# A change to a kernel

A Trainium2 kernel in raw Bass. Each change is traced through the code before it is run; then its result is given, and at the end why.

## The inputs

From the reference program:

~~~python
kernel_name = 'mk_decoder_postln_d1_seqx_r4_14c534'
~~~

The reference program's inputs, by name, type and shape:

~~~text
x: float32 [4, 512, 256]
ctx_1024: float32 [4, 512, 256]
L0_attn_Wq: float32 [256, 128]
L0_attn_Wk: float32 [256, 128]
L0_attn_Wg1: float32 [256, 16]
L0_attn_Wg2: float32 [16, 128]
L0_attn_Wv: float32 [256, 256]
L0_attn_Wg: float32 [256, 256]
L0_attn_bg: float32 [256]
L0_attn_Wo: float32 [256, 256]
L0_xattn_W_q: float32 [256, 256]
L0_xattn_W_k: float32 [256, 256]
L0_xattn_W_v: float32 [256, 256]
L0_xattn_W_o: float32 [256, 256]
L0_xattn_b_o: float32 [256]
L0_ffn_W_r: float32 [256, 256]
L0_ffn_W_k: float32 [256, 256]
L0_ffn_W_v: float32 [256, 256]
L0_ffn_mu_r: float32 [256]
L0_ffn_mu_k: float32 [256]
~~~

## The kernel

This version passes the check below. Parts that the changes do not touch are left out, as marked.

~~~python
from contextlib import ExitStack
import concourse.bass as bass
from concourse import mybir
ALU = mybir.AluOpType
ACT = mybir.ActivationFunctionType
F32 = mybir.dt.float32
BF16 = mybir.dt.bfloat16
AX = mybir.AxisListType
P = 128
B, S, D = 4, 512, 256
H = 16
DK, DV = 8, 16
HD = 16
ND = D // P
NT = S // P
NG = H // 4
EPS = 1e-5
LAG = 5
SLOTS_K = [0, 0, 1, 1, 0, 2]
SLOTS_Q = [0, 1, 0, 1, 2, 0]
VQ = 4
VE = DV // VQ
VR = 2 * VE
NS = 16 * len(SLOTS_K)
NR = NS + 3
STEPS = range(-2, B + 2)
def stages(s):
    return [x if 0 <= x < B else None for x in (s + 2, s + 1, s, s - 1, s - 2)]
SIDE_USES = {
# ... lines 30 to 33 left out
    (4, 0): ("t0", "f", 0), (4, 1): ("t1", "f", 2), (4, 2): ("gy0", "o", 1), (4, 3): ("gy1", "o", 0),
    (5, 3): ("r0", "f", 1), (6, 0): ("gt0", "o", 0), (6, 1): ("gt1", "o", 2), (6, 2): ("r1", "f", 1),
    (7, 0): ("Q0", "o", 2), (7, 1): ("Q1", "o", 0), (8, 1): ("f0", "f", 0), (8, 3): ("f1", "f", 1),
    (11, 3): ("w0", "f", 1), (12, 3): ("w1", "f", 1),
}
def gate_slot(r):
    return 10 if r >= 2 else 9
def scan_slot(s):
    return 5 if s == -1 else 8
def scan_bank(s, name):
    return 7 if s < 0 else 0
MAXIMA = {}
for _which, _slot, _quarters, _heads in (("b", 0, 10 * NT, range(LAG, H)), ("o", 10, 5 * NT, range(LAG))):
    _tiles = [(_h, _i) for _h in _heads for _i in range(NT)]
    for _q in range(_quarters):
        MAXIMA[_slot + _q // NT, _q % NT] = [(_which, *_tile) for _tile in _tiles[
            _q * len(_tiles) // _quarters:(_q + 1) * len(_tiles) // _quarters]]
PARTS = {(2, 3): ("b", 1), (6, 2): ("b", 2), (10, 1): ("b", 3), (14, 0): ("o", 0)}
ROWS = {(3, 2): ("b", 1), (6, 3): ("b", 2), (10, 3): ("b", 3), (14, 3): ("o", 0)}
def number_uses():
    uses, signals, at = {}, {}, {}
    def use(name, batch, bank):
        if batch is None:
            return
        uses[bank] = uses.get(bank, 0) + 1
        if name not in ("o0", "o1"):
            signals[bank] = signals.get(bank, 0) + 1
        at[name, batch] = (bank, uses[bank], signals.get(bank, 0))
    for s in STEPS:
        stage = dict(zip("robfe", stages(s)))
        r = stage["r"]
        for n in range(H):
            for i in range(NT):
                slot = n - scan_slot(s)
                if (slot, i) in ((1, 1), (5, 1)):
                    use(f"o{slot // 4}", stage["r"], scan_bank(s, "o"))
                if r is not None and n == gate_slot(r) and i % 2 == 1:
                    use(f"gz{i // 2}", r, 1)
                if (n, i) in SIDE_USES:
                    name, which, bank = SIDE_USES[n, i]
                    use(name, stage[which], bank)
                for which, h, tile in MAXIMA.get((n, i), []):
                    use(f"m{h}.{tile}", stage[which], 3 + tile % 2)
                if (n, i) in ROWS:
                    which, g = ROWS[n, i]
                    use(f"mr{g}", stage[which], 3)
                use(f"s{n}.{i}", stage["b"], 5 + i % 2)
                if n % 4 == 1 and i == 0:
                    use(f"pv{n // 4}", stage["b"], 7)
    return at
USES = number_uses()
BANK = {name: use[0] for (name, _), use in USES.items()}
FIRST = 1
def count(per, b, n):
    return b * per + (n + FIRST)
def build(nc, t):
    ctx = ExitStack()
    with ctx:
        def sb(name, shape, dt=F32):
            return ctx.enter_context(nc.sbuf_tensor(name, shape, dt))
        counting = []
        def sem(name):
            counting.append(ctx.enter_context(nc.semaphore(name)))
            return counting[-1]
        banks = [ctx.enter_context(nc.psum_tensor(f"bank{i}", [P, 512], F32)) for i in range(8)]
# ... lines 99 to 130 left out
        kT = sb("kT", [P, S])
        kg1 = sb("kg1", [16, S])
        VB = sb("VB", [P, VR, S])
        kz = sb("kz", [P, 3, S])
        ab = sb("ab", [P, 3, S])
        U = sb("U", [P, 2, S])
        St = sb("St", [P, 2, S])
# ... lines 138 to 147 left out
        KS = sb("KS", [NR, H, S], BF16)
        QS = sb("QS", [NR, H, S], BF16)
        Vs = sb("Vs", [P, NT, H, 32])
        MX = sb("MX", [P, H * NT])
        MR = sb("MR", [P, 2, 16])
        MP = sb("MP", [P, 8, 16], BF16)
        mrow = sb("mrow", [48, P], BF16)
        PT = sb("PT", [P, 2, NT, S])
        den = sb("den", [P, S])
        OT = sb("OT", [P, NG, S])
# ... lines 158 to 164 left out
        y3 = rl
        st = [sb(f"st{n}", [P, NT, 6]) for n in range(3)]
        mv = [sb(f"mv{n}", [P, NT, 2]) for n in range(3)]
        rs = [sb(f"rs{n}", [P, NT]) for n in range(3)]
        w_in = ctx.enter_context(nc.semaphore("w_in"))
        w2_in = ctx.enter_context(nc.semaphore("w2_in"))
        cst = ctx.enter_context(nc.semaphore("cst"))
        ks_set = ctx.enter_context(nc.semaphore("ks_set"))
        xT_in = sem("xT_in"); xt_in = sem("xt_in"); cT_in = sem("cT_in")
        v_32 = sem("v_32"); v_out = sem("v_out"); u_done = sem("u_done")
        v_in = [sem(f"v_in{q}") for q in range(VQ)]
        kz_abs = sem("kz_abs"); kz_exp = sem("kz_exp"); kz_ln = sem("kz_ln")
        kz_ls = sem("kz_ls"); decay = sem("decay")
        z_abs = sem("z_abs"); z_exp = sem("z_exp"); z_ln = sem("z_ln"); z_ls = sem("z_ls"); z_sig = sem("z_sig")
        gate_z = sem("gate_z")
        s_done = sem("s_done"); p_done = sem("p_done"); r_done = sem("r_done")
        o_sq = sem("o_sq"); o_rs = sem("o_rs"); o_gate = sem("o_gate"); gated = sem("gated")
        st_done = [sem(f"st{n}_done") for n in range(3)]
        mv_done = [sem(f"mv{n}_done") for n in range(3)]
        ve_done = [sem(f"ve{n}_done") for n in range(3)]
        rs_done = [sem(f"rs{n}_done") for n in range(3)]
        x1_done = sem("x1_done"); x1b_done = sem("x1b_done")
# ... lines 187 to 191 left out
        pv_done = sem("pv_done"); d_sh = sem("d_sh"); d_ln = sem("d_ln"); d_inv = sem("d_inv"); normal = sem("normal")
# ... lines 193 to 199 left out
        W_ALL = 16 * len(loads)
        W2_ALL = 16 * (len(loads2) + 1)
        CST = 8
        out_v = t["out"].rearrange("b (t p) d -> b p t d", p=P)
        xtok_v = t["x"].rearrange("b (t p) d -> b p t d", p=P)
        def full_of(name, b):
            bank, _, signal = USES.get((name, b), (0, 0, 0))
            return full[bank], signal + FIRST
        def free_for(name, b):
            bank, use, _ = USES[name, b]
            return free[bank], use - 1 + FIRST
        def read(name, b):
            bank, use, _ = USES[name, b]
            return free[bank], use + FIRST
        def bank_of(name, b):
            return BANK[name] if b is None else USES[name, b][0]
        def filled(name, b=None):
            return full[bank_of(name, b)]
        def emptied(name, b=None):
            return free[bank_of(name, b)]
        def bank(name, b=None):
            return banks[bank_of(name, b)]
        def tokens(name):
            return bank(name)[:, :].rearrange("p (t n) -> p t n", t=2)
        def values_in(queue, r, q):
            heads = t["v_rows"][r].rearrange("t (h q e) n -> q (t h) (e n)", q=VQ, e=VE)
            at = VE * (q % 2)
            queue.dma_start(VB[:, at:at + VE, :], heads[q].unsqueeze(1).broadcast_to([H, DK, VE * S])).then_inc(v_in[q], 16)
        block = ctx.enter_context(nc.Block())
        @block.sync
        def _(sp):
            sp.dma_start(xT[:, :, :], t["xT"][0]).then_inc(xT_in, 16)
            for dst, name in loads:
                sp.dma_start(dst[tuple(slice(None) for _ in dst.shape)], t[name]).then_inc(w_in, 16)
# ... lines 234 to 257 left out
            for s in STEPS:
# ... lines 259 to 263 left out
                    sp.wait_ge(*full_of("V1", b))
                    sp.dma_start(cT[:, :, :], t["cT"][o]).then_inc(cT_in, 16)
                if e is not None:
                    sp.wait_ge(x3_done, count(NT, e, NT))
                    sp.dma_start(out_v[e], y3[:, :, :]).then_inc(o_out, 16)
                if r is not None:
                    sp.wait_ge(v_32, count(ND, r, ND))
                    sp.dma_start(t["v_rows"][r].rearrange("t p n -> p t n"), full32[:, :, :]).then_inc(v_out, 16)
                    sp.wait_ge(v_out, count(16, r, 16))
                    sp.wait_ge(u_done, count(DV, r, 0))
                    for q in range(2):
                        values_in(sp, r, q)
                if o is not None:
                    for p, part in enumerate((K_hi, K_mid, K_lo)):
                        sp.wait_ge(part, count(1, o, 1))
                        sp.dma_start(t["k_parts"][o, p].rearrange("t p n -> p t n"), parts[:, p, :, :]).then_inc(K_out, 16)
                    keys_in(o, 0)
                    if o + 1 < B:
                        sp.wait_ge(x1_done, count(NT, o, NT))
# ... lines 283 to 293 left out
                if o is not None:
                    keys_in(o, 2)
                    queries_in(o, 2)
            sp.wait_ge(o_out, 16 * B + FIRST)
            sp.wait_ge(v_out, 16 * B + FIRST)
            sp.wait_ge(K_out, 48 * B + FIRST)
            sp.wait_ge(Q_out, 48 * B + FIRST)
        @block.tensor
        def _(pe):
            pe.wait_ge(w_in, W_ALL)
            pe.wait_ge(cst, CST)
            def project(out, w_of, x_of):
                for k in range(ND):
                    ins = pe.matmul(out, w_of(k), x_of(k), start=(k == 0), stop=(k == ND - 1))
                return ins
            def by_feature(name, b, w, m, x):
                pe.wait_ge(*free_for(name, b))
                project(bank(name)[:, :], lambda k: w[:, k, m * P:(m + 1) * P], lambda k: x[:, k, :]).then_inc(filled(name), 1)
            def by_token(name, b, x, w, m, tiles=ND):
                pe.wait_ge(*free_for(name, b))
                for half in range(2):
                    tt = 2 * m + half
                    for k in range(tiles):
                        ins = pe.matmul(bank(name)[:, half * D:(half + 1) * D], x[:, k, tt * P:(tt + 1) * P],
                                        w[:, k, :], start=(k == 0), stop=(k == tiles - 1))
                ins.then_inc(filled(name), 1)
            def turn(name, b, x, m):
                pe.wait_ge(*free_for(name, b))
                for tt in range(NT):
                    ins = pe.transpose(bank(name)[:, tt * P:(tt + 1) * P], x[:, tt, m * P:(m + 1) * P], ident[:, :])
                ins.then_inc(filled(name), 1)
            def reduce_step(a, e):
                g, j, i = e // 8, (e % 8) // 2, e % 2
                pe.wait_ge(p_done, count(DV, a, e + 1))
                if e % 8 == 0:
                    pe.wait_ge(*free_for(f"o{g}", a))
                pe.matmul(bank(f"o{g}", a)[32 * j:32 * j + 32, :], hsel[:, i, :], Pq[:, e % 2, :],
                          start=(i == 0), stop=(i == 1)).then_inc(r_done, 1)
            def max_rows(b, g):
                pe.wait_ge(m_parts, count(NG, b, g + 1))
                pe.wait_ge(*free_for(f"mr{g}", b))
                pe.transpose(bank(f"mr{g}")[:, 0:P // 2].bitcast(BF16),
                             MP[:, :, :].rearrange("p s n -> p (s n)"), identb[:, :]).then_inc(filled(f"mr{g}"), 1)
            def max_tile(b, h, i):
                if h % 4 == 0 and i == 0:
                    pe.wait_ge(K_in[h // 4], count(96, b, 96))
                    pe.wait_ge(Q_in[h // 4], count(96, b, 96))
                n = f"m{h}.{i}"
                pe.wait_ge(*free_for(n, b))
                pe.matmul(bank(n)[:, :], QS[0:NS, h, i * P:(i + 1) * P], KS[0:NS, h, :],
                          start=True, stop=True).then_inc(filled(n), 1)
            def score_tile(b, h, i):
                if i == 0 and h % 4 == 0:
                    pe.wait_ge(m_in, count(16 * NG, b, 16 * (h // 4 + 1)))
                n = f"s{h}.{i}"
                pe.wait_ge(*free_for(n, b))
                pe.matmul(bank(n)[:, :], KS[0:NR, h, i * P:(i + 1) * P], QS[0:NR, h, :],
                          start=True, stop=True).then_inc(filled(n), 1)
            def value_tile(b, h, i):
                g, j = h // 4, h % 4
                pe.wait_ge(*read(f"s{h}.{i}", b))
                if h == 0 and i == 0:
                    pe.wait_ge(*read("V0", b))
                    pe.wait_ge(*read("V1", b))
                if j == 0 and i == 0:
                    pe.wait_ge(*free_for(f"pv{g}", b))
                ins = pe.matmul(bank(f"pv{g}")[32 * j:32 * j + 32, :], Vs[:, i, h, :], PT[:, h % 2, i, :],
                                start=(i == 0), stop=(i == NT - 1))
                if i == NT - 1:
                    ins.then_inc(pv_done, 1)
            def projecting(r, at, slot):
                if at == (1, 0):
                    pe.wait_ge(xT_in, count(16, r, 16))
                    by_feature("gv0", r, wv, 0, xT)
                if at == (1, 1):
                    by_feature("gv1", r, wv, 1, xT)
                if at == (1, 3):
                    pe.wait_ge(*free_for("gg1", r))
                    project(bank("gg1")[0:16, :], lambda k: wg1[:, k, :], lambda k: xT[:, k, :]).then_inc(filled("gg1"), 1)
                if at == (2, 3):
                    pe.wait_ge(*read("gg1", r))
                    pe.wait_ge(*free_for("gg", r))
                    pe.matmul(bank("gg")[:, :], wg2[:, :], kg1[:, :], start=True, stop=True).then_inc(filled("gg"), 1)
                if at == (3, 0):
                    by_feature("gq", r, wq, 0, xT)
                if at == (3, 1):
                    by_feature("gk", r, wk, 0, xT)
                if at in ((gate_slot(r), 1), (gate_slot(r), 3)):
                    m = at[1] // 2
                    by_feature(f"gz{m}", r, wg, m, xT)
                i = at[1]
                if 1 <= slot <= DV // 2 and i % 2 == 1:
                    reduce_step(r, 2 * (slot - 1) + i // 2)
            def gated_end(o, at, slot):
                if slot == DV // 2 and at in ((0, 0), (0, 1)):
                    reduce_step(o, DV - 2 + at[1])
                if at == (1, 2):
                    pe.wait_ge(*read("o0", o))
                    pe.wait_ge(*read("o1", o))
                    pe.wait_ge(*free_for("mean", o))
                    project(bank("mean")[:, :], lambda k: mavg[:, :], lambda k: oS[:, k, :]).then_inc(filled("mean"), 1)
                if at == (2, 2):
                    pe.wait_ge(o_sq, count(1, o, 1))
                    pe.wait_ge(*free_for("var", o))
                    project(bank("var")[:, :], lambda k: mavg[:, :], lambda k: sq[:, k, :]).then_inc(filled("var"), 1)
                if at == (3, 2):
                    pe.wait_ge(w2_in, W2_ALL)
                    pe.wait_ge(cT_in, count(16, o, 16))
                    by_feature("K0", o, xwk, 0, cT)
                if at == (3, 3):
                    by_feature("K1", o, xwk, 1, cT)
                if at == (4, 2):
                    pe.wait_ge(gated, count(1, o, 1))
                    by_token("gy0", o, oS, wo, 0)
                if at == (4, 3):
                    by_token("gy1", o, oS, wo, 1)
                if at == (6, 0):
                    pe.wait_ge(x1_done, count(NT, o, NT))
                    turn("gt0", o, x1, 0)
                if at == (6, 1):
                    turn("gt1", o, x1, 1)
                if at == (7, 0):
                    pe.wait_ge(*read("gt0", o))
                    pe.wait_ge(*read("gt1", o))
                    by_feature("Q0", o, xwq, 0, x1T)
                if at == (7, 1):
                    by_feature("Q1", o, xwq, 1, x1T)
            def feed_forward(f, at):
                if at == (2, 0):
                    pe.wait_ge(normal, count(NG, f, NG))
                    by_token("y0", f, OT, xwo, 0, NG)
                if at == (2, 1):
                    by_token("y1", f, OT, xwo, 1, NG)
                if at == (4, 0):
                    pe.wait_ge(x2_done, count(NT, f, NT))
                    turn("t0", f, x2, 0)
                if at == (4, 1):
                    turn("t1", f, x2, 1)
                if at == (5, 3):
                    pe.wait_ge(mix_done, count(2, f, 1))
                    by_token("r0", f, xr, fwr, 0)
                if at == (6, 2):
                    by_token("r1", f, xr, fwr, 1)
                if at == (8, 1):
                    pe.wait_ge(mix_done, count(2, f, 2))
                    by_feature("f0", f, fwk, 0, xk)
                if at == (8, 3):
                    by_feature("f1", f, fwk, 1, xk)
                if at == (11, 3):
                    pe.wait_ge(ka2, count(2, f, 2))
                    by_token("w0", f, ka, fwv, 0)
                if at == (12, 3):
                    by_token("w1", f, ka, fwv, 1)
            for s in STEPS:
                r, o, b, f, e = stages(s)
                stage = {"r": r, "o": o, "b": b, "f": f, "e": e}
                for n in range(H):
                    for i in range(NT):
# ... lines 452 to 457 left out
                        if f is not None:
                            feed_forward(f, (n, i))
                        if b is not None and n == 0 and i < 2:
                            by_token(f"V{i}", b, cT, xwv, i)
                        for which, h, tile in MAXIMA.get((n, i), []):
                            if stage[which] is not None:
                                max_tile(stage[which], h, tile)
                        if (n, i) in ROWS and stage[ROWS[n, i][0]] is not None:
                            max_rows(stage[ROWS[n, i][0]], ROWS[n, i][1])
                        if n >= 1 and b is not None:
                            value_tile(b, n - 1, i)
                        if n == 0 and f is not None:
                            value_tile(f, H - 1, i)
        @block.scalar
        def _(act):
            act.preload_act_table_set("natural_log_exp_and_others")
            act.wait_ge(w_in, W_ALL)
            act.wait_ge(cst, CST)
            def projecting(r, at, slot):
                if at in ((1, 2), (1, 3)):
                    m = at[1] - 2
                    act.wait_ge(*full_of(f"gv{m}", r))
                    if m == 0:
                        act.wait_ge(Q_lo, count(1, r - 2, 1) if r >= 2 else FIRST)
                    act.activation(full32[:, m, :], bank(f"gv{m}")[:, :], ACT.Copy).then_inc(emptied(f"gv{m}"), 1)
                    act.wait_ge(*read(f"gv{m}", r))
                    act.sem_inc(v_32, 1)
                if at == (2, 0):
                    act.wait_ge(*full_of("gg1", r))
                    act.activation(kg1[:, :], bank("gg1")[0:16, :], ACT.Copy).then_inc(emptied("gg1"), 1)
                if at == (3, 1):
                    act.wait_ge(*full_of("gg", r))
                    act.activation(kz[:, 0, :], bank("gg")[:, :], ACT.Copy).then_inc(emptied("gg"), 1)
                if at == (3, 2):
                    act.wait_ge(*full_of("gq", r))
                    act.wait_ge(p_done, count(DV, r, 0))
                    act.activation(qT[:, :], bank("gq")[:, :], ACT.Copy).then_inc(emptied("gq"), 1)
                if at == (3, 3):
                    act.wait_ge(*full_of("gk", r))
                    act.wait_ge(s_done, count(DV, r, 0))
                    act.activation(kT[:, :], bank("gk")[:, :], ACT.Copy, scale=float(DK) ** -0.5).then_inc(emptied("gk"), 1)
                if at == (3, 3):
                    act.wait_ge(*read("gg", r))
                    act.wait_ge(s_done, count(DV, r, 0))
                    act.activation(ab[:, 0, :], kz[:, 0, :], ACT.Abs).then_inc(kz_abs, 1)
                if at == (4, 0):
                    act.wait_ge(kz_abs, count(1, r, 1))
                    act.activation(ab[:, 0, :], ab[:, 0, :], ACT.Exp, scale=-1.0).then_inc(kz_exp, 1)
                if at == (4, 1):
                    act.wait_ge(kz_exp, count(1, r, 1))
                    act.activation(ab[:, 0, :], ab[:, 0, :], ACT.Ln, bias=one[:, :]).then_inc(kz_ln, 1)
                if at == (5, 1):
                    act.wait_ge(kz_ls, count(1, r, 1))
                    act.activation(ab[:, 0, :], ab[:, 0, :], ACT.Exp, scale=1.0 / 16.0).then_inc(decay, 1)
                if at in ((gate_slot(r), 2), (gate_slot(r) + 1, 1)):
                    m = at[0] - gate_slot(r)
                    act.wait_ge(*full_of(f"gz{m}", r))
                    act.wait_ge(o_gate, count(1, r, 0))
                    act.activation(kz[:, 1 + m, :], bank(f"gz{m}")[:, :], ACT.Identity,
                                   bias=bg[:, m:m + 1]).then_inc(emptied(f"gz{m}"), 1)
                if at == (11, 2):
                    act.wait_ge(*read("gz0", r))
                    act.wait_ge(*read("gz1", r))
                    act.wait_ge(gated, count(1, r, 0))
                    act.activation(ab[:, 1:3, :], kz[:, 1:3, :], ACT.Abs).then_inc(z_abs, 1)
                if at == (12, 0):
                    act.wait_ge(z_abs, count(1, r, 1))
                    act.activation(ab[:, 1:3, :], ab[:, 1:3, :], ACT.Exp, scale=-1.0).then_inc(z_exp, 1)
                if at == (12, 3):
                    act.wait_ge(z_exp, count(1, r, 1))
                    act.activation(ab[:, 1:3, :], ab[:, 1:3, :], ACT.Ln, bias=one[:, :]).then_inc(z_ln, 1)
                if (slot, at[1]) in ((2, 1), (4, 1)):
                    act.wait_ge(u_done, count(DV, r, VE * (slot // 2)))
                    act.wait_ge(v_out, count(16, r, 16))
                    values_in(act, r, slot // 2 + 1)
                if (slot, at[1]) == (5, 0):
                    act.wait_ge(r_done, count(DV, r, 8))
                    act.wait_ge(*full_of("gy1", r - 1))
                    act.activation(oS[:, 0, :], bank("o0", r)[:, :], ACT.Copy).then_inc(emptied("o0", r), 1)
            def gated_end(o, at):
                if at == (0, 3):
                    act.wait_ge(z_ls, count(1, o, 1))
                    act.activation(ab[:, 1:3, :], ab[:, 1:3, :], ACT.Exp).then_inc(z_sig, 1)
                if at == (0, 2):
                    act.wait_ge(r_done, count(DV, o, DV))
                    act.activation(oS[:, 1, :], bank("o1", o)[:, :], ACT.Copy).then_inc(emptied("o1", o), 1)
                if at == (2, 1):
                    act.wait_ge(*read("mean", o))
                    act.activation(sq[:, :, :], oS[:, :, :], ACT.Square).then_inc(o_sq, 1)
                if at == (3, 0):
                    act.wait_ge(*full_of("var", o))
                    act.wait_ge(gate_z, count(1, o, 1))
                    act.activation(rsd, bank("var")[:, :], ACT.Ln, bias=eps[:, :]).then_inc(emptied("var"), 1)
                    act.wait_ge(*read("var", o))
                    act.activation(rsd, rsd, ACT.Exp, scale=-0.5).then_inc(o_rs, 1)
                if at == (4, 0):
                    for m in range(ND):
                        act.wait_ge(*full_of(f"K{m}", o))
                        act.wait_ge(v_out, count(16, min(o + 1, B - 1), 16))
                        act.activation(full32[:, m, :], bank(f"K{m}")[:, :], ACT.Copy).then_inc(emptied(f"K{m}"), 1)
                    act.wait_ge(*read("K0", o))
                    act.wait_ge(*read("K1", o))
# ... lines 560 to 582 left out
            def feed_forward(f, at):
                if at == (4, 2):
                    for m in range(ND):
                        act.wait_ge(*full_of(f"t{m}", f))
                        act.wait_ge(mix_done, count(2, f, 0))
                        act.activation(x2T[:, m, 1:S + 1], bank(f"t{m}")[:, :], ACT.Copy).then_inc(emptied(f"t{m}"), 1)
                if at in ((6, 1), (7, 0)):
                    m = at[0] - 6
                    act.wait_ge(*full_of(f"r{m}", f))
                    act.wait_ge(o_out, count(16, f, 0))
                    act.activation(rl[:, 2 * m:2 * m + 2, :], tokens(f"r{m}"), ACT.Copy).then_inc(emptied(f"r{m}"), 1)
                if at == (8, 1):
                    act.wait_ge(*read("r1", f))
                    act.wait_ge(x3_done, count(NT, f, 0))
                    act.activation(ra[:, :, :], rl[:, :, :], ACT.Abs).then_inc(r_abs, 1)
                if at == (9, 0):
                    act.wait_ge(r_abs, count(1, f, 1))
                    act.activation(ra[:, :, :], ra[:, :, :], ACT.Exp, scale=-1.0).then_inc(r_exp, 1)
                if at == (9, 2):
                    act.wait_ge(r_exp, count(1, f, 1))
                    act.activation(ra[:, :, :], ra[:, :, :], ACT.Ln, bias=one[:, :]).then_inc(r_ln, 1)
                if at in ((8, 3), (9, 1)):
                    m = at[0] - 8
                    act.wait_ge(*full_of(f"f{m}", f))
                    act.wait_ge(*full_of("w1", f - 1))
                    act.activation(ka[:, m, :], bank(f"f{m}")[:, :], ACT.Relu).then_inc(emptied(f"f{m}"), 1)
                    act.wait_ge(*read(f"f{m}", f))
                    act.activation(ka[:, m, :], ka[:, m, :], ACT.Square).then_inc(ka2, 1)
                if at == (10, 3):
                    act.wait_ge(r_ls, count(1, f, 1))
                    act.activation(ra[:, :, :], ra[:, :, :], ACT.Exp).then_inc(r_sig, 1)
            def max_rows(b, g):
                act.wait_ge(*full_of(f"mr{g}", b))
                act.wait_ge(m_in, count(16 * NG, b, 16 * g))
                act.activation(mrow[:, :], bank(f"mr{g}")[0:48, 0:P // 2].bitcast(BF16), ACT.Copy).then_inc(emptied(f"mr{g}"), 1)
                act.wait_ge(*read(f"mr{g}", b))
                act.dma_start(QS[NS:NR, 4 * g:4 * g + 4, :], mrow[:, :]).then_inc(m_in, 16)
            def exp_tile(b, h, i):
                n = f"s{h}.{i}"
                act.wait_ge(*full_of(n, b))
                if i == 0:
                    act.wait_ge(pv_done, FIRST + max(H * b + h - 1, 0))
                act.activation(PT[:, h % 2, i, :], bank(n)[:, :], ACT.Exp).then_inc(emptied(n), 1)
            def unload(b, g):
                act.wait_ge(pv_done, count(H, b, 4 * (g + 1)))
                act.wait_ge(*full_of("y1", b - 1))
                act.activation(OT[:, g, :], bank(f"pv{g}")[:, :], ACT.Copy).then_inc(emptied(f"pv{g}"), 1)
            def invert(b, g):
                act.wait_ge(d_sh, count(NG, b, g + 1))
                act.activation(den[:, :], den[:, :], ACT.Ln).then_inc(d_ln, 1)
                act.wait_ge(d_ln, count(NG, b, g + 1))
                act.activation(den[:, :], den[:, :], ACT.Exp, scale=-1.0).then_inc(d_inv, 1)
            for s in STEPS:
                r, o, b, f, e = stages(s)
                stage = {"r": r, "o": o, "b": b, "f": f, "e": e}
                for n in range(H):
                    group = ((f, NG - 1) if n == 1 else (b, n // 4 - 1)) if n % 4 == 1 else (None, None)
                    for i in range(NT):
                        if i == 0 and group[0] is not None:
                            unload(*group)
                        if r is not None:
                            projecting(r, (n, i), n - scan_slot(s))
                        if f is not None:
                            feed_forward(f, (n, i))
                        if o is not None:
                            gated_end(o, (n, i))
                        if b is not None:
                            exp_tile(b, n, i)
                        if (n, i) in ROWS and stage[ROWS[n, i][0]] is not None:
                            max_rows(stage[ROWS[n, i][0]], ROWS[n, i][1])
                        if i == 2 and group[0] is not None:
                            invert(*group)
                        if n == 0 and i == 3 and b is not None:
                            for m in range(2):
                                act.wait_ge(*full_of(f"V{m}", b))
                                act.wait_ge(pv_done, count(H, b, 0))
                                act.activation(Vs[:, 2 * m:2 * m + 2, :, 0:HD],
                                               bank(f"V{m}")[:, :].rearrange("p (t h e) -> p t h e", t=2, e=HD),
                                               ACT.Copy).then_inc(emptied(f"V{m}"), 1)
        @block.vector
        def _(dve):
# ... lines 664 to 670 left out
            dve.tensor_copy(identb[:, :], ident[:, :]).then_inc(cst, 1)
            dve.memset(Vs[:, :, :, HD:HD + 1], 1.0).then_inc(ks_set, 1)
            dve.memset(Vs[:, :, :, HD + 1:32], 0.0).then_inc(ks_set, 1)
            dve.memset(KS[NS:NR, :, :], -1.0).then_inc(ks_set, 1)
            dve.wait_ge(cst, CST)
            def first_rest(hi, r1, b):
                dve.wait_ge(hi, count(1, b, 1))
                dve.tensor_tensor(full32[:, :, :], full32[:, :, :], parts[:, 0, :, :], ALU.subtract).then_inc(r1, 1)
            def second_rest(mid, lo, b):
                dve.wait_ge(mid, count(1, b, 1))
                dve.tensor_tensor(parts[:, 2, :, :], full32[:, :, :], parts[:, 1, :, :], ALU.subtract).then_inc(lo, 1)
            def statistics(n, src, b):
                for tt in range(NT):
                    ins = dve.bn_stats(st[n][:, tt, :], src[:, tt, :])
                ins.then_inc(st_done[n], 1)
                dve.wait_ge(st_done[n], count(1, b, 1))
                for tt in range(NT):
                    ins = dve.bn_aggr(mv[n][:, tt, :], st[n][:, tt, :])
                ins.then_inc(mv_done[n], 1)
            def norm(n, src, dst, done, b):
                dve.wait_ge(rs_done[n], count(1, b, 1))
                for tt in range(NT):
                    dve.tensor_scalar(dst[:, tt, :], src[:, tt, :], mv[n][:, tt, 0:1], rs[n][:, tt:tt + 1],
                                      ALU.subtract, ALU.mult).then_inc(done, 1)
            def projecting(r, at, slot):
                if at == (4, 2):
                    dve.wait_ge(kz_ln, count(1, r, 1))
                    dve.scalar_tensor_tensor(ab[:, 0, :], kz[:, 0, :], 0.0, ab[:, 0, :], ALU.min, ALU.subtract)\
                       .then_inc(kz_ls, 1)
                i = at[1]
                if 0 <= slot < DV // 2:
                    e = 2 * slot + i // 2
                    if i % 2 == 0 and r == 0:
                        dve.wait_ge(v_in[e // VE], count(16, r, 16))
                        if e == 0:
                            dve.wait_ge(*read("gk", r))
                        dve.tensor_tensor(U[:, e % 2, :], kT[:, :], VB[:, e % VR, :], ALU.mult).then_inc(u_done, 1)
                    if i % 2 == 1:
                        dve.wait_ge(u_done, count(DV, r, e + 1))
                        if e == 1 or e == 0:
                            dve.wait_ge(decay, count(1, r, 1))
                        dve.wait_ge(p_done, count(DV, r, max(e - 1, 0)))
                        dve.tensor_tensor_scan(St[:, e % 2, :], ab[:, 0, :], U[:, e % 2, :], 0.0, ALU.mult, ALU.add)\
                           .then_inc(s_done, 1)
            def gated_end(o, at):
                if at == (4, 1):
                    first_rest(K_hi, K_r1, o)
                if at == (7, 3):
                    first_rest(Q_hi, Q_r1, o)
                if at == (8, 2):
                    second_rest(Q_mid, Q_lo, o)
                if at == (0, 1):
                    dve.wait_ge(z_ln, count(1, o, 1))
                    dve.scalar_tensor_tensor(ab[:, 1:3, :], kz[:, 1:3, :], 0.0, ab[:, 1:3, :], ALU.min, ALU.subtract)\
                       .then_inc(z_ls, 1)
                if at == (2, 0):
                    dve.wait_ge(*full_of("mean", o))
                    for g in range(ND):
                        ins = dve.tensor_tensor(oS[:, g, :], oS[:, g, :], bank("mean")[:, :], ALU.subtract)
                    ins.then_inc(emptied("mean"), 1)
                if at == (5, 0):
                    for m in range(2):
                        dve.wait_ge(*full_of(f"gy{m}", o))
                        if m == 0:
                            dve.wait_ge(xt_in, count(16, o, 16))
                        dve.tensor_tensor(xtok[:, 2 * m:2 * m + 2, :], tokens(f"gy{m}"),
                                          xtok[:, 2 * m:2 * m + 2, :], ALU.add).then_inc(emptied(f"gy{m}"), 1)
                    dve.wait_ge(*read("gy0", o))
                    dve.wait_ge(*read("gy1", o))
                    statistics(0, xtok, o)
                if at == (5, 2):
                    dve.wait_ge(x1b_done, count(1, o, 0))
                    dve.wait_ge(*full_of("gt1", o - 1))
                    norm(0, xtok, x1, x1_done, o)
            def feed_forward(f, at):
                xb = x1b[:, f % 2, :, :]
                if at == (2, 2):
                    for m in range(2):
                        dve.wait_ge(*full_of(f"y{m}", f))
                        if m == 0:
                            dve.wait_ge(x1b_done, count(1, f, 1))
                        dve.tensor_tensor(xb[:, 2 * m:2 * m + 2, :], tokens(f"y{m}"),
                                          xb[:, 2 * m:2 * m + 2, :], ALU.add).then_inc(emptied(f"y{m}"), 1)
                if at == (2, 3):
                    dve.wait_ge(*read("y0", f))
                    dve.wait_ge(*read("y1", f))
                    statistics(1, xb, f)
                if at == (3, 1):
                    dve.wait_ge(*full_of("t1", f - 1))
                    dve.wait_ge(x3_done, count(NT, f, 0))
                    norm(1, xb, x2, x2_done, f)
                if at == (4, 3):
                    dve.wait_ge(*read("t0", f))
                    dve.wait_ge(*read("t1", f))
                    dve.wait_ge(*full_of("f1", f - 1))
                    dve.tensor_tensor(xk[:, :, :], x2T[:, :, 1:S + 1], x2T[:, :, 0:S], ALU.subtract).then_inc(mix_p, 1)
                if at in ((5, 1), (6, 1)):
                    mu, dst = ((mur, xr), (muk, xk))[at[0] - 5]
                    dve.wait_ge(mix_p, count(1, f, 1))
                    dve.wait_ge(*full_of("r1", f - 1))
                    for m in range(ND):
                        ins = dve.scalar_tensor_tensor(dst[:, m, :], xk[:, m, :], mu[:, m:m + 1], x2T[:, m, 0:S],
                                                       ALU.mult, ALU.add)
                    ins.then_inc(mix_done, 1)
                if at == (10, 1):
                    dve.wait_ge(r_ln, count(1, f, 1))
                    dve.scalar_tensor_tensor(ra[:, :, :], rl[:, :, :], 0.0, ra[:, :, :], ALU.min, ALU.subtract)\
                       .then_inc(r_ls, 1)
                if at in ((12, 1), (13, 1)):
                    m = at[0] - 12
                    dve.wait_ge(r_sig, count(1, f, 1))
                    dve.wait_ge(*full_of(f"w{m}", f))
                    dve.tensor_tensor(ra[:, 2 * m:2 * m + 2, :], tokens(f"w{m}"),
                                      ra[:, 2 * m:2 * m + 2, :], ALU.mult).then_inc(emptied(f"w{m}"), 1)
# ... lines 785 to 793 left out
            def max_tile(b, h, i):
                n = f"m{h}.{i}"
                dve.wait_ge(*full_of(n, b))
                if h % 4 == 0 and i == 0:
                    dve.wait_ge(m_parts, count(NG, b - 1, h // 4 + 1) if b else FIRST)
                dve.tensor_reduce(MX[:, NT * h + i:NT * h + i + 1], bank(n)[:, :], AX.X, ALU.max).then_inc(emptied(n), 1)
            def spread(b, g):
                dve.wait_ge(*read(f"pv{g}", b))
                dve.wait_ge(normal, count(NG, b, g))
                dve.stream_shuffle(den[:, :], OT[:, g, :], [HD] * 32).then_inc(d_sh, 1)
            def normalise(b, g):
                dve.wait_ge(d_inv, count(NG, b, g + 1))
                dve.tensor_tensor(OT[:, g, :], OT[:, g, :], den[:, :], ALU.mult).then_inc(normal, 1)
# ... lines 807 to 828 left out
        def _(pool):
# ... lines 830 to 832 left out
            def second_rest(mid, lo, b):
                pool.wait_ge(mid, count(1, b, 1))
                pool.tensor_tensor(parts[:, 2, :, :], full32[:, :, :], parts[:, 1, :, :], ALU.subtract).then_inc(lo, 1)
            def inverse_deviation(n, b):
                pool.wait_ge(mv_done[n], count(1, b, 1))
                pool.tensor_tensor(rs[n][:, :], mv[n][:, :, 1], eps4[:, :], ALU.add).then_inc(ve_done[n], 1)
                pool.wait_ge(ve_done[n], count(1, b, 1))
                pool.tensor_tensor(rs[n][:, :], rs[n][:, :], mhalf[:, :], ALU.pow).then_inc(rs_done[n], 1)
            def projecting(r, at, slot):
                i = at[1]
                if r > 0 and 0 <= slot < DV // 2 and i % 2 == 0:
                    e = 2 * slot + i // 2
                    pool.wait_ge(v_in[e // VE], count(16, r, 16))
                    if e == 0:
                        pool.wait_ge(*read("gk", r))
                        pool.wait_ge(*full_of("var", r - 1))
                    if e >= 2:
                        pool.wait_ge(s_done, count(DV, r, e - 1))
                    pool.tensor_tensor(U[:, e % 2, :], kT[:, :], VB[:, e % VR, :], ALU.mult).then_inc(u_done, 1)
                done = 2 * slot + i // 2 - 1
                if i % 2 == 1 and 0 <= done < DV - 1:
                    multiply(r, done)
                if (slot, i) == (DV // 2 - 1, NT - 1):
                    multiply(r, DV - 1)
            def multiply(r, e):
                pool.wait_ge(s_done, count(DV, r, e + 1))
                if e == 0:
                    pool.wait_ge(*read("gq", r))
                pool.wait_ge(r_done, count(DV, r, max(e - 1, 0)))
                pool.tensor_tensor(Pq[:, e % 2, :], qT[:, :], St[:, e % 2, :], ALU.mult).then_inc(p_done, 1)
            def gated_end(o, at):
                if at == (1, 0):
                    pool.wait_ge(z_sig, count(1, o, 1))
                    pool.tensor_tensor(kz[:, 1:3, :], kz[:, 1:3, :], ab[:, 1:3, :], ALU.mult).then_inc(gate_z, 1)
                if at == (2, 1):
                    pool.wait_ge(o_sq, count(1, o, 1))
                    pool.wait_ge(gate_z, count(1, o, 1))
                    pool.tensor_tensor(oS[:, :, :], oS[:, :, :], kz[:, 1:3, :], ALU.mult).then_inc(o_gate, 1)
                if at == (3, 1):
                    pool.wait_ge(o_rs, count(1, o, 1))
                    pool.wait_ge(o_gate, count(1, o, 1))
                    pool.tensor_tensor(oS[:, :, :], oS[:, :, :], rsd.unsqueeze(1).broadcast_to([P, ND, S]),
                                       ALU.mult).then_inc(gated, 1)
                if at == (5, 0):
                    second_rest(K_mid, K_lo, o)
                if at == (5, 1):
                    inverse_deviation(0, o)
                if at == (6, 3):
                    pool.wait_ge(w2_in, W2_ALL)
                    pool.wait_ge(x1_done, count(NT, o, NT))
                    pool.wait_ge(x2_done, count(NT, o - 1, 0) if o else FIRST)
                    pool.tensor_tensor(x1b[:, o % 2, :, :], x1[:, :, :], xbo[:, :].unsqueeze(1).broadcast_to([P, NT, D]),
                                       ALU.add).then_inc(x1b_done, 1)
            def feed_forward(f, at):
                if at == (2, 3):
                    inverse_deviation(1, f)
# ... lines 889 to 917 left out
    def rows(w):
        return np.ascontiguousarray(w.reshape(-1, P, w.shape[1]).transpose(1, 0, 2))
    def by_feature(x):
        return np.ascontiguousarray(x.transpose(0, 2, 1).reshape(B, ND, P, S).transpose(0, 2, 1, 3))
# ... lines 922 to 944 left out
def kernel(**inputs):
# ... lines 946 to 950 left out
    for name, a in layouts({k: np.asarray(v) for k, v in inputs.items()}).items():
        arrays[f"in_{name}"] = np.ascontiguousarray(a)
        t[name] = nc.dram_tensor(f"in_{name}", a.shape, mybir.dt.from_np(a.dtype), kind="ExternalInput").ap()
    for name in ("k_parts", "q_parts"):
        t[name] = nc.dram_tensor(name, (B, 3, ND, P, S), BF16, kind="Internal").ap()
    t["v_rows"] = nc.dram_tensor("v_rows", (B, ND, P, S), F32, kind="Internal").ap()
    t["out"] = nc.dram_tensor("out_0", (B, S, D), F32, kind="ExternalOutput").ap()
# ... lines 958 to 961 left out
~~~

## The check

Each version is built for the chip and then run in the instruction-level simulator with its race detector on. The run must end, and the outputs must be finite and agree with the reference within bounds. A version can fail by a data race, a semaphore race, a deadlock, NaN or inf, wrong values, a read of memory that it has not written, or a refusal by the build. The simulator fills memory that was never written with NaN and refuses most reads of bytes that still belong to an earlier tile. The race detector takes semaphore waits and drains, with what follows from them, as order. Queue order serves between TensorE's matmuls and transposes, except in the row-tile case below; on another engine it does not order a compute instruction's write after an earlier compute instruction's read, whatever the distance. It also counts as data races, when nothing orders them, two engines on one PSUM bank and 32-partition quadrant, reads included; two matmuls from different row tiles of one tiling mode into one bank and quadrant; and two Pool instructions in which different Q7 cores both read or both write the same 16 partitions, the cores being counted from each operand's start partition. A wait on an engine's compute instruction covers its earlier compute instructions. Most reads of SBUF or PSUM bytes last written under another tensor's name are refused, padding included.

## Change 1, to the kernel above

~~~diff
--- before.py
+++ after.py
@@ -40,6 +40,8 @@
     return 10 if r >= 2 else 9
 def scan_slot(s):
     return 5 if s == -1 else 8
+def decay_slot(s):
+    return (5, 1) if s < 0 else (7, 3)
 def scan_bank(s, name):
     return 7 if s < 0 else 0
 MAXIMA = {}
@@ -69,6 +71,8 @@
                     use(f"o{slot // 4}", stage["r"], scan_bank(s, "o"))
                 if r is not None and n == gate_slot(r) and i % 2 == 1:
                     use(f"gz{i // 2}", r, 1)
+                if r is not None and (n, i) == decay_slot(s):
+                    use("decay", r, 5 if s < 0 else 2)
                 if (n, i) in SIDE_USES:
                     name, which, bank = SIDE_USES[n, i]
                     use(name, stage[which], bank)
@@ -171,10 +175,10 @@
         cst = ctx.enter_context(nc.semaphore("cst"))
         ks_set = ctx.enter_context(nc.semaphore("ks_set"))
         xT_in = sem("xT_in"); xt_in = sem("xt_in"); cT_in = sem("cT_in")
-        v_32 = sem("v_32"); v_out = sem("v_out"); u_done = sem("u_done")
+        v_32 = sem("v_32"); v_out = sem("v_out"); u_dve = sem("u_dve"); u_pool = sem("u_pool")
         v_in = [sem(f"v_in{q}") for q in range(VQ)]
         kz_abs = sem("kz_abs"); kz_exp = sem("kz_exp"); kz_ln = sem("kz_ln")
-        kz_ls = sem("kz_ls"); decay = sem("decay")
+        kz_ls = sem("kz_ls");
         z_abs = sem("z_abs"); z_exp = sem("z_exp"); z_ln = sem("z_ln"); z_ls = sem("z_ls"); z_sig = sem("z_sig")
         gate_z = sem("gate_z")
         s_done = sem("s_done"); p_done = sem("p_done"); r_done = sem("r_done")
@@ -221,6 +225,11 @@
             return banks[bank_of(name, b)]
         def tokens(name):
             return bank(name)[:, :].rearrange("p (t n) -> p t n", t=2)
+        def product_of(r, e):
+            if r == 0:
+                return u_dve, e + 1 + FIRST
+            made = DV // 2 * (r - 1) + e // 2 + 1
+            return (u_dve, DV + made + FIRST) if e % 2 else (u_pool, made + FIRST)
         def values_in(queue, r, q):
             heads = t["v_rows"][r].rearrange("t (h q e) n -> q (t h) (e n)", q=VQ, e=VE)
             at = VE * (q % 2)
@@ -270,7 +279,9 @@
                     sp.wait_ge(v_32, count(ND, r, ND))
                     sp.dma_start(t["v_rows"][r].rearrange("t p n -> p t n"), full32[:, :, :]).then_inc(v_out, 16)
                     sp.wait_ge(v_out, count(16, r, 16))
-                    sp.wait_ge(u_done, count(DV, r, 0))
+                    if r > 0:
+                        sp.wait_ge(*product_of(r - 1, DV - 2))
+                        sp.wait_ge(*product_of(r - 1, DV - 1))
                     for q in range(2):
                         values_in(sp, r, q)
                 if o is not None:
@@ -342,25 +353,27 @@
                 pe.wait_ge(*free_for(n, b))
                 pe.matmul(bank(n)[:, :], QS[0:NS, h, i * P:(i + 1) * P], KS[0:NS, h, :],
                           start=True, stop=True).then_inc(filled(n), 1)
-            def score_tile(b, h, i):
-                if i == 0 and h % 4 == 0:
-                    pe.wait_ge(m_in, count(16 * NG, b, 16 * (h // 4 + 1)))
-                n = f"s{h}.{i}"
-                pe.wait_ge(*free_for(n, b))
-                pe.matmul(bank(n)[:, :], KS[0:NR, h, i * P:(i + 1) * P], QS[0:NR, h, :],
-                          start=True, stop=True).then_inc(filled(n), 1)
-            def value_tile(b, h, i):
-                g, j = h // 4, h % 4
-                pe.wait_ge(*read(f"s{h}.{i}", b))
-                if h == 0 and i == 0:
+            def score_tile(b, n, j):
+                g, kt, h = n // 4, n % 4, 4 * (n // 4) + j
+                if j == 0 and kt == 0:
+                    pe.wait_ge(m_in, count(16 * NG, b, 16 * (g + 1)))
+                name = f"s{n}.{j}"
+                pe.wait_ge(*free_for(name, b))
+                pe.matmul(bank(name)[:, :], KS[0:NR, h, kt * P:(kt + 1) * P], QS[0:NR, h, :],
+                          start=True, stop=True).then_inc(filled(name), 1)
+            def value_row(b, n):
+                g, kt = n // 4, n % 4
+                pe.wait_ge(*read(f"s{n}.{NT - 2}", b))
+                pe.wait_ge(*read(f"s{n}.{NT - 1}", b))
+                if n == 0:
                     pe.wait_ge(*read("V0", b))
                     pe.wait_ge(*read("V1", b))
-                if j == 0 and i == 0:
+                if kt == 0:
                     pe.wait_ge(*free_for(f"pv{g}", b))
-                ins = pe.matmul(bank(f"pv{g}")[32 * j:32 * j + 32, :], Vs[:, i, h, :], PT[:, h % 2, i, :],
-                                start=(i == 0), stop=(i == NT - 1))
-                if i == NT - 1:
-                    ins.then_inc(pv_done, 1)
+                for j in range(4):
+                    ins = pe.matmul(bank(f"pv{g}")[32 * j:32 * j + 32, :], Vs[:, kt, 4 * g + j, :], PT[:, n % 2, j, :],
+                                    start=(kt == 0), stop=(kt == NT - 1))
+                ins.then_inc(pv_done, 1)
             def projecting(r, at, slot):
                 if at == (1, 0):
                     pe.wait_ge(xT_in, count(16, r, 16))
@@ -464,16 +477,16 @@
                                 max_tile(stage[which], h, tile)
                         if (n, i) in ROWS and stage[ROWS[n, i][0]] is not None:
                             max_rows(stage[ROWS[n, i][0]], ROWS[n, i][1])
-                        if n >= 1 and b is not None:
-                            value_tile(b, n - 1, i)
-                        if n == 0 and f is not None:
-                            value_tile(f, H - 1, i)
+                        if i == 1 and n >= 1 and b is not None:
+                            value_row(b, n - 1)
+                        if i == 1 and n == 0 and f is not None:
+                            value_row(f, H - 1)
         @block.scalar
         def _(act):
             act.preload_act_table_set("natural_log_exp_and_others")
             act.wait_ge(w_in, W_ALL)
             act.wait_ge(cst, CST)
-            def projecting(r, at, slot):
+            def projecting(r, at, slot, decay_at):
                 if at in ((1, 2), (1, 3)):
                     m = at[1] - 2
                     act.wait_ge(*full_of(f"gv{m}", r))
@@ -506,9 +519,10 @@
                 if at == (4, 1):
                     act.wait_ge(kz_exp, count(1, r, 1))
                     act.activation(ab[:, 0, :], ab[:, 0, :], ACT.Ln, bias=one[:, :]).then_inc(kz_ln, 1)
-                if at == (5, 1):
+                if at == decay_at:
                     act.wait_ge(kz_ls, count(1, r, 1))
-                    act.activation(ab[:, 0, :], ab[:, 0, :], ACT.Exp, scale=1.0 / 16.0).then_inc(decay, 1)
+                    act.wait_ge(*free_for("decay", r))
+                    act.activation(bank("decay", r)[:, :], ab[:, 0, :], ACT.Exp, scale=1.0 / 16.0).then_inc(filled("decay", r), 1)
                 if at in ((gate_slot(r), 2), (gate_slot(r) + 1, 1)):
                     m = at[0] - gate_slot(r)
                     act.wait_ge(*full_of(f"gz{m}", r))
@@ -527,7 +541,8 @@
                     act.wait_ge(z_exp, count(1, r, 1))
                     act.activation(ab[:, 1:3, :], ab[:, 1:3, :], ACT.Ln, bias=one[:, :]).then_inc(z_ln, 1)
                 if (slot, at[1]) in ((2, 1), (4, 1)):
-                    act.wait_ge(u_done, count(DV, r, VE * (slot // 2)))
+                    act.wait_ge(*product_of(r, VE * (slot // 2) - 2))
+                    act.wait_ge(*product_of(r, VE * (slot // 2) - 1))
                     act.wait_ge(v_out, count(16, r, 16))
                     values_in(act, r, slot // 2 + 1)
                 if (slot, at[1]) == (5, 0):
@@ -617,12 +632,12 @@
                 act.activation(mrow[:, :], bank(f"mr{g}")[0:48, 0:P // 2].bitcast(BF16), ACT.Copy).then_inc(emptied(f"mr{g}"), 1)
                 act.wait_ge(*read(f"mr{g}", b))
                 act.dma_start(QS[NS:NR, 4 * g:4 * g + 4, :], mrow[:, :]).then_inc(m_in, 16)
-            def exp_tile(b, h, i):
-                n = f"s{h}.{i}"
-                act.wait_ge(*full_of(n, b))
-                if i == 0:
-                    act.wait_ge(pv_done, FIRST + max(H * b + h - 1, 0))
-                act.activation(PT[:, h % 2, i, :], bank(n)[:, :], ACT.Exp).then_inc(emptied(n), 1)
+            def exp_tile(b, n, j):
+                name = f"s{n}.{j}"
+                act.wait_ge(*full_of(name, b))
+                if j == 0:
+                    act.wait_ge(pv_done, FIRST + max(H * b + n - 1, 0))
+                act.activation(PT[:, n % 2, j, :], bank(name)[:, :], ACT.Exp).then_inc(emptied(name), 1)
             def unload(b, g):
                 act.wait_ge(pv_done, count(H, b, 4 * (g + 1)))
                 act.wait_ge(*full_of("y1", b - 1))
@@ -641,7 +656,7 @@
                         if i == 0 and group[0] is not None:
                             unload(*group)
                         if r is not None:
-                            projecting(r, (n, i), n - scan_slot(s))
+                            projecting(r, (n, i), n - scan_slot(s), decay_slot(s))
                         if f is not None:
                             feed_forward(f, (n, i))
                         if o is not None:
@@ -700,18 +715,26 @@
                 i = at[1]
                 if 0 <= slot < DV // 2:
                     e = 2 * slot + i // 2
-                    if i % 2 == 0 and r == 0:
+                    if i % 2 == 0 and (r == 0 or e % 2 == 1):
                         dve.wait_ge(v_in[e // VE], count(16, r, 16))
                         if e == 0:
                             dve.wait_ge(*read("gk", r))
-                        dve.tensor_tensor(U[:, e % 2, :], kT[:, :], VB[:, e % VR, :], ALU.mult).then_inc(u_done, 1)
+                        if r > 0 and e == 1:
+                            dve.wait_ge(*read("gk", r))
+                            dve.wait_ge(*full_of("var", r - 1))
+                        if e >= 2:
+                            dve.wait_ge(s_done, count(DV, r, e - 1))
+                        dve.tensor_tensor(U[:, e % 2, :], kT[:, :], VB[:, e % VR, :], ALU.mult).then_inc(u_dve, 1)
                     if i % 2 == 1:
-                        dve.wait_ge(u_done, count(DV, r, e + 1))
-                        if e == 1 or e == 0:
-                            dve.wait_ge(decay, count(1, r, 1))
+                        dve.wait_ge(*product_of(r, e))
+                        if e == 0:
+                            dve.wait_ge(*full_of("decay", r))
                         dve.wait_ge(p_done, count(DV, r, max(e - 1, 0)))
-                        dve.tensor_tensor_scan(St[:, e % 2, :], ab[:, 0, :], U[:, e % 2, :], 0.0, ALU.mult, ALU.add)\
-                           .then_inc(s_done, 1)
+                        dve.tensor_tensor_scan(St[:, e % 2, :], bank("decay", r)[:, :], U[:, e % 2, :], 0.0,
+                                               ALU.mult, ALU.add).then_inc(s_done, 1)
+                        if e == DV - 1:
+                            dve.wait_ge(s_done, count(DV, r, DV))
+                            dve.sem_inc(emptied("decay", r), 1)
             def gated_end(o, at):
                 if at == (4, 1):
                     first_rest(K_hi, K_r1, o)
@@ -840,15 +863,15 @@
                 pool.tensor_tensor(rs[n][:, :], rs[n][:, :], mhalf[:, :], ALU.pow).then_inc(rs_done[n], 1)
             def projecting(r, at, slot):
                 i = at[1]
-                if r > 0 and 0 <= slot < DV // 2 and i % 2 == 0:
-                    e = 2 * slot + i // 2
+                if r > 0 and 0 <= slot < DV // 2 and i == 0:
+                    e = 2 * slot
                     pool.wait_ge(v_in[e // VE], count(16, r, 16))
                     if e == 0:
                         pool.wait_ge(*read("gk", r))
                         pool.wait_ge(*full_of("var", r - 1))
                     if e >= 2:
                         pool.wait_ge(s_done, count(DV, r, e - 1))
-                    pool.tensor_tensor(U[:, e % 2, :], kT[:, :], VB[:, e % VR, :], ALU.mult).then_inc(u_done, 1)
+                    pool.tensor_tensor(U[:, e % 2, :], kT[:, :], VB[:, e % VR, :], ALU.mult).then_inc(u_pool, 1)
                 done = 2 * slot + i // 2 - 1
                 if i % 2 == 1 and 0 <= done < DV - 1:
                     multiply(r, done)
~~~

### Trace

1. Hunks in order.
- `decay_slot(s)`: (5,1) for s<0, else (7,3).
- `number_uses`: a use "decay" in PSUM bank 5 (s<0) or 2.
- Semaphores: `u_done` and `decay` go; `u_dve` and `u_pool` come.
- `product_of(r, e)`: names the semaphore and count of product e.
- SP: the VB refill waits on products 14 and 15 of r-1.
- PE: `score_tile` takes key tile n%4 and head 4g+j; `value_row` does four heads at i==1 in place of `value_tile`.
- ACT: the decay Exp now writes PSUM; `values_in` has new waits; `exp_tile` is reindexed.
- DVE: makes odd products for r>0; the scan reads PSUM; a `sem_inc` empties the bank.
- Pool: makes only even products for r>0.

2. Do the names and counts exist? `decay_slot` stands before `USES = number_uses()`. The semaphore total is unchanged, and both new ones come from `sem(...)`, hence in `counting`. `BANK["decay"]` would hold only the last bank, 2, but every use passes r: `bank("decay", r)`, `filled("decay", r)`, `emptied("decay", r)`. Through `bank_of` these take `USES[name, b][0]`, so 5 for r=0,1 and 2 for r=2,3.

3. Is decay in bank 5 clear of the scores? b is None at s=-2 and s=-1, so no "s" use is counted there then. Uses 1 and 2 of bank 5 are decay 0 and 1, and s0.0 of batch 0 follows. Its `free_for` asks for both DVE increments. Decay 0 is freed at (15,3) of s=-2, decay 1 at (12,3) of s=-1. ACT fills decay 1 only after `free_for("decay", 1)`. The increments on `full[5]` by ACT and later PE are thus in one chain.

4. Is decay in bank 2 clear for s=0 and 1? Printed bank-2 uses are t1 (4,1), gt1 (6,1), Q0 (7,0); then decay at (7,3). No printed use of bank 2 falls from (8,0) to (15,3). The next step's uses (some in left-out lines 30 to 33) wait on the freed count. DVE reaches that at e=15, n=15, i=3, needing `p_done` 14, hence multiply 13, hence reduce 11; PE issues reduce 13 by (15,3) itself. No cycle through next-step PE work.

5. Can ACT block itself at (7,3)? `act.wait_ge(*free_for("decay", r))` asks that Q0 be read. The ACT copy of Q0 lies in left-out `gated_end` lines. DVE has `first_rest(Q_hi, ...)` at (7,3); in the K chain PE is at (3,3), ACT at (4,0), DVE at (4,1). PE's Q1 is at (7,1), which fits an ACT copy at (7,2), but that line is not printed. The printed lines show no cycle; this point stays as residual doubt.

6. Is the scan's operand legal and ordered? ACT may write fp32 PSUM, and the Trainium skill's PSUM page allows one PSUM tensor input to a VectorE instruction; U is in SBUF, so there is one. DVE waits `full_of("decay", r)` at e==0, and all later scans sit behind that wait on DVE. The bank is released by `dve.sem_inc` after `dve.wait_ge(s_done, count(DV, r, DV))`, so the scans are complete rather than merely issued. PE, ACT and DVE never meet in that bank.

7. Who reuses `ab[:, 0, :]`? ACT's Exp reads it; the next Abs, at (3,3) of the next r, writes it. ACT order alone would not order write after read, but `act.wait_ge(s_done, count(DV, r, 0))` needs scans that themselves waited for the decay fill. Closed. `kz[:, 0, :]` at (3,1): ACT already waited `kz_ls` for the earlier DVE read.

8. `product_of` by hand. r=0, e=15: u_dve 17. r=1, e=0: made 1, u_pool 2. r=1, e=1: u_dve 16+1+1=18, DVE's 17th product plus FIRST. r=3, e=15: made 8*2+7+1=24, u_dve 41: 16+24 products plus one. r=3, e=14: u_pool 25. All agree with the increments.

9. VB refill. SP for r=1 waits u_dve 16 and 17; for r=2 it waits u_pool 9 and u_dve 25, all readers of r=1. ACT at slot 2: VE*1-2=2 and 3, before q=2 overwrites VB[0:4]; at slot 4: products 6 and 7, before VB[4:8]. With one wait for each engine, earlier products on that engine are covered. Product 3 is issued by DVE at slot 1, i=2, earlier than ACT's slot 2.

10. U reuse. e>=2: `s_done` count e-1 means scans through e-2 are done, on both engines. DVE's e=1 for r>0 rewrites U[1], read by scan 15 of r-1: `read("gk", r)` comes from an ACT copy that waited `s_done, count(DV, r, 0)`. The `full_of("var", r - 1)` wait is carried over to DVE too, so a buffer shared with `sq` would also be guarded; that declaration is left out. The scan's own read of a DVE product waits `product_of(r, e)`. kT is rewritten only after all scans, each behind its product.

11. Attention indices. n=0..3 give g=0, kt=0..3, heads 0..3; n=15 gives g=3, kt=3, heads 12..15. m_in is waited at n=4g for `QS[NS:NR, 4g:4g+4]`, covering all four heads. PE issues max tiles with the K_in/Q_in waits earlier. The last read of group g stays at n=4g+3, so refills by the left-out `keys_in` meet the same slot span.

12. `value_row`. It waits s{n}.2 and s{n}.3, so all four Exps. PT[n%2, j] holds key tile kt of head 4g+j, matching `Vs[:, kt, 4 * g + j, :]`. Open groups: four accumulate in bank 7 across four rows, each starting at kt==0. The PSUM page clears bits only over the quadrants written; outputs are 32 partitions at 32j, so the starts do not wipe each other. The contraction is 128 rows, so no row tiles differ.

13. pv_done rises once a row: 4 per group, 16 per batch. `unload` waits 4(g+1): row 4g+3, issued at (4g+4,1), before ACT's (4g+5,0). `exp_tile` at n waits 16b+n-1 rows, so row n-2 has left PT[n%2]; for b=1, n=0: 15 rows, row 14. Does PE stall at (n+1,1) on s{n}.3? ACT issues that at (n,3) and its pv wait needs row n-2 only, issued at (n-1,1). No cycle. The boundary row 15 goes at (0,1) of the next step, before ACT's Vs rewrite, which waits `count(H, b, 0)`.

14. Weighing. No fault was found in the printed lines. The riskiest new access is the scan's PSUM read of decay in bank 2, closed by the `full_of` wait, the `s_done` wait before `sem_inc`, and `free_for` on both sides. The residual risk is the unseen slot of ACT's Q0 copy. The forecast is that the version passes.

Verdict before the run: it passes the check (chance of passing: 84 in 100).

### Result

The version passed the check. It also gave the right result on a Trainium2 chip.

## Why change 1 passed

A near version failed with a data race:

~~~text
RaceCondition: Single-core race (core 0)
WRITE(U) without proper synchronization with prior op READ(U) which is DVE instruction #65, but this WRITE is only synchronized with DVE instructions through #64.
Prior Instruction I-4255 : DVE TensorScalarPtr wait:S[p_done]>=17 out=[dt.float32@St_set+512:[[1024, 128], [1, 512]]] in=[dt.float32@bank5_set:[[512, 128], [1, 512]], 0, dt.float32@U_set+512:[[1024, 128], [1, 512]]] op0=AluOpType.mult reverse0=False op1=AluOpType.add reverse1=False apply_transpose=False is_tensor_scalar_addr=False is_scalar_tensor_tensor=True is_tensor_tensor_scan=True negate_second_output=False  update:S[s_done]++1
[cut]
~~~

From that version to this one:

~~~diff
--- before.py
+++ after.py
@@ -723,4 +723,6 @@
                             dve.wait_ge(*read("gk", r))
                             dve.wait_ge(*full_of("var", r - 1))
+                        if e >= 2:
+                            dve.wait_ge(s_done, count(DV, r, e - 1))
                         dve.tensor_tensor(U[:, e % 2, :], kT[:, :], VB[:, e % VR, :], ALU.mult).then_inc(u_dve, 1)
                     if i % 2 == 1:
~~~

The place most easily broken is DVE's rewrite of `U[:, e % 2, :]`, which the scan two products earlier still reads. The code's `s_done` wait keeps it right; the rule comes from the check: off TensorE, queue order does not order a compute instruction's write after an earlier compute instruction's read.

In the near version's message the reader is I-4255. `p_done>=17` with `U_set+512` and `bank5_set` gives r=1, e=1: 16 + max(0, 0) + 1 = 17. The write is not named; likely it is DVE's product e=3 of r=1, the next writer of `U[:, 1, :]`.

Without the added lines, that product waits only on `v_in`. Scan 2, between them on DVE, waits `product_of(1, 2)`, a `u_pool` count, and `p_done` for multiply 0. Both trace back to scan 0, not scan 1. Cover stops likely at product 1, the "through #64" of the message; #65 is scan 1.

The added `dve.wait_ge(s_done, count(DV, r, e - 1))` asks for 16 + 2 + 1 = 19, so scans 0 and 1 of r=1 are done.

In the kernel before, Pool made these products behind the same wait. For r=0, DVE's scan e+1 waited for DVE's own product e+1, issued after scan e, and so covered scan e. Splitting products between Pool and DVE breaks that chain.

The trace in hindsight. The forecast was right. Step 10 decided it: "`s_done` count e-1 means scans through e-2 are done, on both engines" is the protection the near version lacked. Step 14 ranked the decay bank as riskiest, though the near run broke at U; step 10 had still closed U.

Step 5 rested on a left-out line, ACT's copy of Q0. The passing check settles that doubt for the simulator, and the reported chip run gave the right result. Step 4 also leaned on printed uses only, with part of `SIDE_USES` left out; the same runs found no conflict there.

To carry over. When products that alternate between two buffers are split over two engines, check that each writer itself waits for the scan that last read its buffer. A wait on the other engine's product may reach back only to the scan before that one.
